# A change to a kernel

A Trainium2 kernel in raw Bass. Each change is traced through the code before it is run; then its result is given, and at the end why.

## The inputs

From the reference program:

~~~python
kernel_name = 'mk_hybrid_d1_jaxref_r4_de6e15'
~~~

The reference program's inputs, by name, type and shape:

~~~text
L0_attn_a_x: float32 [8, 512, 256]
L0_attn_a_ln1_g: float32 [256]
L0_attn_a_ln1_b: float32 [256]
L0_attn_a_ln2_g: float32 [256]
L0_attn_a_ln2_b: float32 [256]
L0_attn_a_rms_w: float32 [256]
L0_attn_a_in_proj_w: float32 [256, 512]
L0_attn_a_conv_w: float32 [256, 4]
L0_attn_a_conv_b: float32 [256]
L0_attn_a_x_proj_w: float32 [256, 96]
L0_attn_a_dt_proj_w: float32 [64, 256]
L0_attn_a_dt_proj_b: float32 [256]
L0_attn_a_A_log: float32 [256, 16]
L0_attn_a_D_param: float32 [256]
L0_attn_a_out_proj_w: float32 [256, 256]
L0_attn_a_ffn_w1: float32 [256, 1024]
L0_attn_a_ffn_b1: float32 [1024]
L0_attn_a_ffn_w2: float32 [1024, 256]
L0_attn_a_ffn_b2: float32 [256]
L0_attn_b_w_att_val: float32 [16, 16, 16]
L0_attn_b_wv_w: float32 [256, 256]
L0_attn_b_wv_b: float32 [256]
L0_attn_b_out_w: float32 [256, 256]
L0_attn_b_out_b: float32 [256]
L0_ffn_wf: float32 [256, 256]
L0_ffn_uf: float32 [256, 256]
L0_ffn_bf: float32 [256]
L0_ffn_wi: float32 [256, 256]
L0_ffn_ui: float32 [256, 256]
L0_ffn_bi: float32 [256]
L0_ffn_wc: float32 [256, 256]
L0_ffn_uc: float32 [256, 256]
L0_ffn_bc: float32 [256]
L0_ffn_wo: float32 [256, 256]
L0_ffn_uo: float32 [256, 256]
L0_ffn_bo: float32 [256]
L0_ffn_in_c: float32 [256]
~~~

## The kernel

This version passes the check below. Parts that the changes do not touch are left out, as marked.

~~~python
import numpy as np
import concourse.bass as bass
from concourse import mybir
from contextlib import ExitStack
F32 = mybir.dt.float32
BF16 = mybir.dt.bfloat16
ALU = mybir.AluOpType
ACT = mybir.ActivationFunctionType
AXIS = mybir.AxisListType
P = 128
D = 256
NB, L = 8, 512
NT = L // P
NF = D // P
NS = 16
SG = 4
EB = P // SG
NJ = D // EB
TAPS = 4
RANK = 64
HID = 4 * D
NH, HD = 16, 16
HU = NH // 2
VW = 32
EPS = 1e-5
VEC = {}
# ... lines 27 to 29 left out
NVEC = sum(w for _, w in VEC.values())
ROWS = ["ln1_g", "ln1_b", "ffn_b2", "bo"]
ATT_ROWS = ["wv_b", "out_b"]
OPS = {
# ... lines 34 to 41 left out
def marks(after):
    for mark in after:
        if isinstance(mark, list):
            yield from marks(mark)
        elif mark is not None:
            yield mark
def op(name, *operands, **modes):
    return name, operands, modes
def size(ap):
    return int(np.prod(ap.shape[1:]))
# ... lines 52 to 67 left out
    def __init__(self, queue, issues, after, sem, by):
        self.queue, self.issues, self.after, self.sem, self.by = queue, issues, after, sem, by
    def start(self):
        return max([self.queue.free] + [Queue.due.get(m, 0.0) for m in marks(self.after)])
# ... lines 72 to 96 left out
    def __init__(self, sem, slow=1.0, least=0.0):
        self.sem, self.count, self.passed, self.steps, self.least = sem, 0, {}, [], least
        self.free, self.slow = 0.0, slow
    def waits(self, after):
        need = {}
        for mark in marks(after):
            s, v = mark
            if v > self.passed.get(s, 0):
                need[s] = max(need.get(s, 0), v)
        return list(need.items())
    def do(self, issue, *after):
        return Step(self, [issue], after, self, 1)
    def quiet(self, issue, *after):
        return Step(self, [issue], after, None, 0)
    def group(self, issues, *after):
        return Step(self, issues, after, self, 1)
    def emit(self, eng):
        for need, issue, sem, by in self.steps:
            for s, v in need:
                eng.wait_ge(s, v)
            name, operands, modes = issue
            ins = OPS[name](eng)(*operands, **modes)
            if sem is not None:
                ins.then_inc(sem, by)
class Arrival:
    issued, free = 0.0, 0.0
    def __init__(self, sem):
        self.sem, self.count = sem, 0
    def load(self, queue, out, in_, *after):
        return Step(queue, [op("dma_start", out, in_)], after, self, 16)
class Ring:
    def __init__(self, items):
        self.items = [(x, None) for x in items]
    def take(self):
        return self.items.pop(0)
    def give(self, item, *marks):
        self.items.append((item, list(marks)))
WAIT = "wait"
def grab(ring):
    while not ring.items:
        yield WAIT
    return ring.take()
def until(there):
    while not there():
        yield WAIT
class Stream:
    def __init__(self, steps):
        self.steps, self.step, self.over, self.handicap = steps, WAIT, False, 0.0
    def go(self, mark=None):
        try:
            self.step = self.steps.send(mark)
        except StopIteration:
            self.over = True
# ... lines 150 to 168 left out
def build(nc, t_in, out):
    ctx = ExitStack()
    with ctx:
        sem = lambda name: ctx.enter_context(nc.semaphore(name))
        Queue.due, Arrival.issued, Arrival.free = {}, 0.0, 0.0
        pe, act, dve, sp = (Queue(sem(n)) for n in ("pe_done", "act_done", "dve_done", "sp_done"))
        pool = Queue(sem("pool_done"), 2.05, 950.0)
        arrive = lambda name: Arrival(sem(name))
        ARENA = 53180
        arena = ctx.enter_context(nc.sbuf_tensor("arena", [P, ARENA], F32))
# ... lines 179 to 193 left out
        psum = ctx.enter_context(nc.psum_tensor("psum", [P, 8, L], F32))
        bank = lambda i: psum[:, i, :]
        dram = lambda name, shape, dt: nc.dram_tensor(name, shape, dt, kind="Internal").ap()
# ... lines 197 to 199 left out
        part_dram = [dram(f"parts{i}", (2, 3, D, L), BF16) for i in range(2)]
# ... lines 201 to 220 left out
        row = lambda name: rows[:, ROWS.index(name), :]
        over_tiles = lambda r: r.unsqueeze(1).to_broadcast([P, NT, D])
# ... lines 223 to 232 left out
        xc = [sb(NF, L) for _ in range(2)]
# ... lines 234 to 243 left out
        dd_out = sb(NF, 2, L)
        NSLOT = 6
        ddb = sb(NSLOT, 2, L)
        bcb = [sb(2, 2, L) for _ in range(2)]
# ... lines 248 to 254 left out
        on = sb(NT, HU * HD)
# ... lines 256 to 267 left out
        cuo = sb(NT, D)
        x2 = [sb(NT, D) for _ in range(3)]
        x_ring = Ring([sb(NT * D) for _ in range(4)])
        tmp2 = Ring([sb(NT * D) for _ in range(3)])
# ... lines 272 to 274 left out
        parts = [sb(3, NF, L, dt=BF16) for _ in range(2)]
# ... lines 276 to 278 left out
        tok = lambda v: v.rearrange("p (t d) -> p t d", t=NT)
        feat = lambda v: v.rearrange("p (f t) -> p f t", f=NF)
        load = w_small.load
# ... lines 282 to 286 left out
        small_ready = load(sp, rows, t_in["rows"].partition_broadcast(P)).now()
# ... lines 288 to 306 left out
        def start_state(*after):
            z = pool.do(op("memset", c_state, 0.0), *after).now()
            for f in range(NF):
                z = pool.do(op("tensor_scalar", c_state[:, f, :], c_state[:, f, :], col("in_c", f), None, ALU.add), z, small_ready).now()
            return z
        def normalise(src, dst, ready, which, free=None):
            st, m, r = stats[which], mv[which], rstd[which]
            for t in range(NT):
                a = yield dve.do(op("bn_stats", st[:, t, :], src[:, t, :]), ready)
            for t in range(NT):
                b_ = yield dve.do(op("bn_aggr", m[:, t, :], st[:, t, :]), a)
            c = yield dve.do(op("tensor_scalar", r.unsqueeze(2), m[:, :, 1:2], EPS, None, ALU.add), b_)
            c = yield pool.do(op("tensor_tensor", r, r, neg_half, ALU.pow), c, minus_half)
            for t in range(NT):
                d_ = yield dve.do(op("tensor_scalar", dst[:, t, :], src[:, t, :], m[:, t, 0:1], r[:, t:t + 1],
                                                           ALU.subtract, ALU.mult), c, free)
            return d_
        def turn(src, f, ready, to, free):
            return pe.group([op("transpose", to[:, t * P:(t + 1) * P], src[:, t, f * P:(f + 1) * P], ident)
                             for t in range(NT)], ready, free, small_ready)
        def product(outs, *after):
            for o, terms in outs:
                for k, (l, r) in enumerate(terms):
                    issue = op("matmul", o, l, r, start=k == 0, stop=k == len(terms) - 1)
                    done = yield (pe.do if k == len(terms) - 1 else pe.quiet)(issue, *after)
            return done
        def halves(v):
            return v.rearrange("p (u d) -> p u d", u=2)
        def token_halves():
            return [slice(0, 2), slice(2, 4)]
        def token_product(ps, tiles, lhsT, rhs, *after):
            return product([(halves(ps)[:, t - tiles.start, :], [(lhsT[:, k, t * P:(t + 1) * P], rhs[:, k, :]) for k in range(NF)])
                            for t in range(tiles.start, tiles.stop)], *after)
        def gate_step(b, x_new, ready, x_give, banks, tmp, state, xwo_arrive, xwo_out):
# ... lines 341 to 360 left out
            for g, (fn, sc) in [(1, (ACT.Tanh, 0.5)), (2, (ACT.Tanh, 1.0)), (0, (ACT.Tanh, 0.5))]:
                gt, free = yield from grab(tmp)
                for f in range(NF):
                    ps, ps_free = yield from grab(banks)
                    w = slice(g * D + f * P, g * D + (f + 1) * P)
                    mm = yield from product([(ps, [(wx[:, k, w], feat(xrT)[:, k, :]) for k in range(NF)]
                                              + [(uh[:, k, w], c_state[:, k, :]) for k in range(NF)])],
                                            xrT_done, ps_free, gate_ready, state["c"])
                    bias = half_bias[:, 2 * g + f:2 * g + f + 1] if g < 2 else col("bc", f)
                    done = yield act.do(op("activation", feat(gt)[:, f, :], ps, fn, bias=bias, scale=sc), mm, free, made_bias)
                    banks.give(ps, done)
                gates.append((gt, done))
                if g == 2:
                    (gi, i_ok), (gc, c_ok) = gates
                    d_ = yield dve.do(op("scalar_tensor_tensor", feat(gi), feat(gi), 1.0, feat(gc), ALU.add, ALU.mult), i_ok, c_ok)
                    tmp.give(gc, d_)
            tmp.give(xrT, mm)
            gf, f_ok = gates[2]
            a = yield dve.do(op("scalar_tensor_tensor", feat(gf), feat(gf), 1.0, c_state, ALU.add, ALU.mult), f_ok, state["c"])
            s = yield dve.do(op("tensor_tensor", gf, gf, gi, ALU.add), a, d_)
            state["c"] = yield dve.do(op("tensor_scalar", c_state, feat(gf), 0.5, None, ALU.mult), s, mm)
            for gt in (gf, gi):
                tmp.give(gt, state["c"])
        y_banks = [bank(0), bank(1)]
        banks1 = Ring([bank(i) for i in range(2, 8)])
        zeros = pool.do(op("memset", c_state, 0.0)).now()
        cleared = [act.do(op("activation", x, c_state[:, 0, :], ACT.Copy), zeros).now() for x, _ in banks1.items]
        banks1.items = [(x, [m]) for (x, _), m in zip(banks1.items, cleared)]
        state = {"c": start_state(cleared), "sent": []}
        bc_sent, bc_in = [arrive(f"bc_out{i}") for i in range(2)], [arrive(f"bc_in{i}") for i in range(2)]
        dd_sent, dd_in = arrive("dd_out"), [arrive(f"dd_in{i}") for i in range(NSLOT)]
        x_sent = [arrive(f"x_sent{i}") for i in range(2)]
        xwo_sent = [arrive(f"xwo_sent{i}") for i in range(2)]
        S = {"xc": {}, "sz": {}, "xh": {}, "xb2": {}, "dd": {}, "bc": {}, "y_free": [None] * NF, "scans": 0, "yT": {}, "du": {}, "fed": [], "scanned": [], "z": {}, "xi": {}, "convs": 0, "dd_read": {},
             "bc_read": {}, "xi_free": None, "dbc_free": None, "dd_out_free": None, "xc_free": [None, None],
             "sz_free": [None, None], "xh_free": [None, None], "ddb_free": [None] * NSLOT, "bcb_free": [None, None],
             "x_sent": {}, "bc_src": {}, "dd_src": {}, "bcb_freed": [-1, -1],
             "dd_loads": 0, "dd_used": 0, "backs": 0, "back_loads": 0, "outs": 0, "x_back_free": None, "xh_read": {}, "xh_back_free": None, "gates": 0}
        xh_sent = [arrive(f"xh_sent{i}") for i in range(4)]
        back_in = arrive("back_in")
        def back_loads():
            for b in range(NB):
                yield from until(lambda: b in S["xh"] and S["backs"] == b)
                yield back_in.load(sp, x_back, t_in["x"][b].rearrange("(t p) d -> p t d", p=P), S["x_back_free"])
                S["x_back"] = yield back_in.load(sp, xh_back, xh_dram[b % 4].rearrange("t p d -> p t d"), S["xh"][b], S["xh_back_free"])
                S["xh_read"][b] = S["x_back"]
                S["back_loads"] = b + 1
        def x_fetches():
            for b in range(1, NB):
                yield from until(lambda: b - 1 in S["xh"])
                x_loads[b] = yield load_x(b, S["xh"][b - 1])
        def mamba_front(b):
            i = b % 2
            yield from until(lambda: b in x_loads)
            x_ok = x_loads[b]
            xn_ok = yield from normalise(x_front, x_front, x_ok, 0)
            h, f2 = yield from grab(tmp)
            h0_ok = yield from normalise(x_front, tok(h), xn_ok, 0, f2)
            hg_ok = yield pool.do(op("tensor_tensor", tok(h), tok(h), over_tiles(row("ln1_g")), ALU.mult), h0_ok, small_ready)
            h_ok = yield pool.do(op("tensor_tensor", tok(h), tok(h), over_tiles(row("ln1_b")), ALU.add), hg_ok)
            xh_ok = yield pool.do(op("tensor_tensor", x_front, x_front, tok(h), ALU.add), h_ok)
            S["xh"][b] = yield xh_sent[b % 4].load(sp, xh_dram[b % 4].rearrange("t p d -> p t d"), x_front, xh_ok, S["xh_read"].get(b - 4))
            mT, f3 = yield from grab(tmp)
            for t in range(NT):
                q = yield dve.do(op("tensor_tensor_reduce", out=tok(mT)[:, t, :], in0=tok(h)[:, t, :], in1=tok(h)[:, t, :],
                                    scale=1.0, scalar=0.0, op0=ALU.mult, op1=ALU.add,
                                    accum_out=rstd[0][:, t:t + 1]), h_ok, f3)
            q = yield dve.do(op("tensor_scalar", rstd[0], rstd[0], 1.0 / D, EPS, ALU.mult, ALU.add), q)
            q = yield pool.do(op("tensor_tensor", rstd[0], rstd[0], neg_half, ALU.pow), q)
            for t in range(NT):
                m_ok = yield dve.do(op("tensor_scalar", tok(h)[:, t, :], tok(h)[:, t, :], rstd[0][:, t:t + 1], None, ALU.mult),
                                    q, xh_ok)
            for f in range(NF):
                ps, pf = yield from grab(banks1)
                turned = yield turn(tok(h), f, m_ok, ps, pf)
                mT_ok = yield act.do(op("activation", feat(mT)[:, f, :], ps, ACT.Copy, scale=col("rms_w", f)), turned, q)
                banks1.give(ps, mT_ok)
            tmp.give(h, turned)
            for part in range(2):
                if part == 0:
                    yield from until(lambda: S["convs"] >= b)
                else:
                    yield from until(lambda: S["outs"] >= b - 1)
                for f in range(NF):
                    ps, pf = yield from grab(banks1)
                    mm = yield from product([(ps, [(w_in[:, k, part * D + f * P:part * D + (f + 1) * P], feat(mT)[:, k, :])
                                                   for k in range(NF)])], mT_ok, pf, mamba_ready)
                    if part == 0:
                        xi_ok = ok = yield act.do(op("activation", xi_pad[:, f, TAPS - 1:], ps, ACT.Copy), mm, S["xi_free"], zero_pad)
                    else:
                        z_ok = ok = yield act.do(op("activation", sz[i][:, f, :], ps, ACT.Copy, scale=0.5), mm, S["sz_free"][i])
                    banks1.give(ps, ok)
            tmp.give(mT, mm)
            S["z"][b], S["xi"][b] = z_ok, xi_ok
        def mamba_middle(b):
# ... lines 456 to 458 left out
            for f in range(NF):
                w = lambda k, f=f: conv_half[:, f * TAPS + k:f * TAPS + k + 1]
                c_ok = yield dve.do(op("tensor_scalar", feat(cv)[:, f, :], xi_pad[:, f, TAPS - 1:], w(TAPS - 1),
                                                                  conv_half[:, 8 + f:9 + f], ALU.mult, ALU.add), xi_ok, fc, made_conv)
                for k in range(TAPS - 1):
                    c_ok = yield dve.do(op("scalar_tensor_tensor", feat(cv)[:, f, :], xi_pad[:, f, k:k + L], w(k),
                                                                                  feat(cv)[:, f, :], ALU.mult, ALU.add), c_ok)
            S["xi_free"] = c_ok
            S["convs"] = b + 1
            th, tz = dd_out[:, :, 0, :], dd_out[:, :, 1, :]
            th_ok = yield act.do(op("activation", th, feat(cv), ACT.Tanh), c_ok, S["dd_out_free"])
            tz_ok = yield act.do(op("activation", tz, sz[i], ACT.Tanh), z_ok, S["dd_out_free"])
            xc_ok = yield dve.do(op("scalar_tensor_tensor", xc[i], th, 1.0, feat(cv), ALU.add, ALU.mult), th_ok, S["xc_free"][i])
            tmp_middle.give(cv, xc_ok)
            S["sz"][b] = yield dve.do(op("scalar_tensor_tensor", sz[i], tz, 1.0, sz[i], ALU.add, ALU.mult), tz_ok)
            ps, pf = yield from grab(banks1)
            nr = RANK + 2 * NS
            mm = yield from product([(ps[0:nr, :], [(w_xp[:, k, :], xc[i][:, k, :]) for k in range(NF)])], xc_ok, pf)
            dbc_ok = yield act.do(op("activation", dbc[0:nr, :], ps[0:nr, :], ACT.Copy), mm, S["dbc_free"])
            banks1.give(ps, dbc_ok)
            sent = yield bc_sent[i].load(sp, bc_dram[i], dbc[RANK:nr, :], dbc_ok, S["bc_read"].get(b - 2))
            src = bc_dram[i].rearrange("(c s q g) t -> s q c g t", c=2, s=SG, q=2)
            S["bc_src"][b] = (src, sent)
            v, fv = yield from grab(tmp_middle)
            for f in range(NF):
                ps, pf = yield from grab(banks1)
                mm = yield from product([(ps, [(w_dt[0:RANK, f * P:(f + 1) * P], dbc[0:RANK, :])])], dbc_ok, pf)
                v_ok = yield act.do(op("activation", feat(v)[:, f, :], ps, ACT.Identity, bias=col("dt_b", f)), mm, fv)
                banks1.give(ps, v_ok)
            S["dbc_free"] = [mm, sent]
            u, fu = yield from grab(tmp_middle)
            ln, w_ = dd_out[:, :, 0, :], dd_out[:, :, 1, :]
            a_ok = yield dve.do(op("scalar_tensor_tensor", u, v, -1.0, v, ALU.mult, ALU.min), v_ok, fu)
            u_ok = yield act.do(op("activation", u, u, ACT.Exp), a_ok)
            w_ok = yield dve.do(op("tensor_scalar", w_, feat(u), 1.0, -1.0, ALU.add, ALU.add), u_ok, S["sz"][b])
            ln_ok = yield act.do(op("activation", ln, feat(u), ACT.Ln, bias=1.0), u_ok, xc_ok)
            r_ok = yield dve.do(op("tensor_tensor", w_, feat(u), w_, ALU.subtract), w_ok)
            s_ok = yield dve.do(op("tensor_tensor", ln, ln, w_, ALU.add), r_ok, ln_ok)
            d_ok = yield dve.do(op("scalar_tensor_tensor", ln, feat(v), 0.0, ln, ALU.max, ALU.add), s_ok)
            tmp_middle.give(u, r_ok, ln_ok)
            tmp_middle.give(v, d_ok)
            S["du"][b] = du_ok = yield pool.do(op("tensor_tensor", dd_out[:, :, 1, :], dd_out[:, :, 0, :], xc[i], ALU.mult), d_ok)
            sent = yield dd_sent.load(sp, dd_dram[i].rearrange("(f p) c t -> p f c t", p=P), dd_out, d_ok, du_ok, S["dd_read"].get(b - 2))
            S["dd_out_free"] = sent
            S["dd_src"][b] = sent
        def bc_spread():
            for b in range(NB):
                for q in range(2):
                    yield from until(lambda: b in S["bc_src"] and S["bcb_freed"][q] == b - 1)
                    src, sent = S["bc_src"][b]
                    for s in range(SG):
                        got = yield bc_in[q].load(sp, bcb[q][s * EB:(s + 1) * EB], src[s, q].partition_broadcast(EB), sent,
                                                  S["bcb_free"][q])
                    S["bc"][b, q] = got
                    S["bc_read"].setdefault(b, []).append(got)
        def dd_spread():
            for n in range(NB * NJ):
                b, j, place = n // NJ, n % NJ, n % NSLOT
                yield from until(lambda: n < S["dd_used"] + NSLOT and b in S["dd_src"])
                for s in range(SG):
                    got = yield dd_in[place].load(sp, ddb[s * EB:(s + 1) * EB, place, :, :],
                                                  dd_dram[b % 2][j * EB:(j + 1) * EB], S["dd_src"][b], S["ddb_free"][place])
                S["dd"][b, j] = got
                S["dd_read"].setdefault(b, []).append(got)
        def scan_feed(b):
            for f in range(NF):
                for q in range(2):
                    for jj in range(NJ // NF):
                        j = f * (NJ // NF) + jj
                        place = (b * NJ + j) % NSLOT
                        yield from until(lambda: (b, j) in S["dd"] and (b, q) in S["bc"])
                        hb, fh = yield from grab(hb_ring)
                        bx_ok = yield pool.do(op("tensor_tensor", hb, ddb[:, place, 1:2, :].to_broadcast([P, 2, L]),
                                                 bcb[q][:, 0, :, :], ALU.mult), S["dd"][b, j], S["bc"][b, q], fh)
                        dA, fa = yield from grab(dA_ring)
                        for g in range(2):
                            ai = j * SG + 2 * q + g
                            dA_ok = yield act.do(op("activation", dA[:, g, :], ddb[:, place, 0, :], ACT.Exp,
                                                    scale=A_neg[:, ai:ai + 1]), S["dd"][b, j], fa, made_A)
                        if q == 1:
                            S["ddb_free"][place] = [dA_ok, bx_ok]
                            S["dd_used"] += 1
                        S["fed"].append((dA, dA_ok, hb, bx_ok))
        def mamba_scan(b):
            i = b % 2
            for f in range(NF):
                for q in range(2):
                    held = []
                    for jj in range(NJ // NF):
                        yield from until(lambda: S["fed"])
                        dA, dA_ok, hb, bx_ok = S["fed"].pop(0)
                        for g in range(2):
                            h_ok = yield dve.do(op("tensor_tensor_scan", hb[:, g, :], dA[:, g, :], hb[:, g, :], 0.0,
                                                   ALU.mult, ALU.add), dA_ok, bx_ok)
                        dA_ring.give(dA, h_ok)
                        hc_ok = yield dve.do(op("tensor_tensor", hb, hb, bcb[q][:, 1, :, :], ALU.mult), h_ok)
                        held.append((hb, hc_ok))
                    if f == NF - 1:
                        S["bcb_free"][q], S["bcb_freed"][q] = hc_ok, b
                    S["scanned"].append((b, f, q, held))
        def mamba_sum(b):
            i = b % 2
            for f in range(NF):
                for q in range(2):
                    yield from until(lambda: S["scanned"])
                    _, _, _, held = S["scanned"].pop(0)
                    y_ok = yield pe.group([op("matmul", y_banks[f][jj * EB:(jj + 1) * EB, :], sel, hb[:, g, :],
                                              start=(q == 0 and g == 0), stop=(q == 1 and g == 1))
                                           for g in range(2) for jj, (hb, _) in enumerate(held)],
                                          [m for _, m in held], S["y_free"][f], small_ready)
                    for hb, _ in held:
                        hb_ring.give(hb, y_ok)
                a = yield dve.do(op("scalar_tensor_tensor", xc[i][:, f, :], xc[i][:, f, :], col("D", f), y_banks[f],
                                    ALU.mult, ALU.add), y_ok, S["du"][b])
                S["y_free"][f] = a
                S["yT"][b] = yield dve.do(op("tensor_tensor", xc[i][:, f, :], xc[i][:, f, :], sz[i][:, f, :], ALU.mult), a)
            S["sz_free"][i] = S["yT"][b]
            S["scans"] = b + 1
        def mamba_back(b):
# ... lines 578 to 580 left out
            for tiles in token_halves():
                ps, pf = yield from grab(banks1)
                mm = yield from token_product(ps, tiles, xc[i], w_out, S["yT"][b], pf)
                x1_ok = yield dve.do(op("tensor_tensor", xh_back[:, tiles, :], halves(ps), xh_back[:, tiles, :], ALU.add), mm, loaded)
                banks1.give(ps, x1_ok)
            S["xc_free"][i] = mm
            S["outs"] = b + 1
            h2, f2 = yield from grab(tmp_back)
            h2_ok = yield from normalise(xh_back, tok(h2), x1_ok, 1, f2)
            xb2_ok = yield pool.do(op("tensor_tensor", x_back, x_back, over_tiles(row("ffn_b2")), ALU.add), loaded)
            s_ok = yield pool.do(op("tensor_tensor", x_back, x_back, xh_back, ALU.add), x1_ok, xb2_ok)
            S["xh_back_free"] = [s_ok, h2_ok]
            hT, f3 = yield from grab(tmp_back)
            for f in range(NF):
                ps, pf = yield from grab(banks1)
                turned = yield turn(tok(h2), f, h2_ok, ps, pf)
                hT_ok = yield act.do(op("activation", feat(hT)[:, f, :], ps, ACT.Identity, scale=col("ln2_g", f),
                                        bias=col("ln2_b", f)), turned, f3)
# ... lines 599 to 603 left out
            nh = HID // P
            r, fr = yield from grab(tmp_back)
            r_free = [fr, fr]
            def second(c, r_ok):
                for t in range(NT):
                    done = yield (pe.do if t == NT - 1 else pe.quiet)(
                        op("matmul", halves(acc[t // 2][0])[:, t % 2, :], feat(r)[:, c % 2, t * P:(t + 1) * P], w2[:, c, :],
                           start=(c == 0 and t % 2 == 0), stop=(c == nh - 1), skip_group_check=True), r_ok, acc[0][1], acc[1][1])
                r_free[c % 2] = done
# ... lines 613 to 624 left out
            for tiles, (ps, _) in zip(token_halves(), acc):
                x_ok = yield dve.do(op("tensor_tensor", x_back[:, tiles, :], halves(ps), x_back[:, tiles, :], ALU.add), mm2, s_ok)
                banks1.give(ps, x_ok)
            sent = yield x_sent[i].load(sp, x_dram[0][b].rearrange("t p d -> p t d"), x_back, x_ok)
            S["x_sent"][b] = sent
            S["x_new"] = x_ok
        def fronts():
            for b in range(NB):
                yield from mamba_front(b)
        def middles():
            for b in range(NB):
                yield from until(lambda: b in S["z"])
                yield from mamba_middle(b)
        def feeds():
            for b in range(NB):
                yield from scan_feed(b)
        def scans():
            for b in range(NB):
                yield from mamba_scan(b)
        def sums():
            for b in range(NB):
                yield from mamba_sum(b)
        def backs():
            for b in range(NB):
                yield from until(lambda: S["scans"] > b)
                yield from mamba_back(b)
                yield from until(lambda: S["backs"] > b)
        def gates():
            for b in range(NB):
                yield from until(lambda: b in S["x_sent"])
                def give(mark):
                    S["backs"], S["x_back_free"] = b + 1, [mark, S["x_sent"][b]]
                yield from gate_step(b, x_back, S["x_new"], give, banks1, tmp_gate, state, xwo_sent, xwo_dram[0])
                S["gates"] = b + 1
        def final_state(banks, *after):
            for tiles in token_halves():
                ps, pf = yield from grab(banks)
                mm = yield from token_product(ps, tiles, c_state, uo, state["c"], pf)
                done = yield dve.do(op("tensor_tensor", cuo[:, tiles, :], halves(ps),
                                       row("bo").unsqueeze(1).to_broadcast([P, 2, D]), ALU.add), mm, *after)
                banks.give(ps, done)
            state["cuo"], state["c_read"] = done, mm
        def first_final_state():
            yield from until(lambda: S["gates"] == NB and early)
            yield from final_state(banks1, early)
        qk_rows = {"q": [0, 0, 1, 1, 0, 2], "k": [0, 1, 0, 1, 2, 0]}
        nrow = 6 * HD
        NU = 2 * NB
        x2_in, xwo_in = [arrive(f"x2_in{i}") for i in range(2)], [arrive(f"xwo_in{i}") for i in range(2)]
        part_sent = [arrive(f"part_sent{i}") for i in range(2)]
        qk_in = [arrive(f"qk_in{i}") for i in range(3)]
        nm_sent, nm_in = arrive("max_sent"), [arrive(f"max_in{i}") for i in range(3)]
        x3_sent = [arrive(f"x3_sent{i}") for i in range(2)]
        xwo2_sent = [arrive(f"xwo2_sent{i}") for i in range(2)]
        first_sent = state["sent"]
        early = []
        everything = []
        T = {"x2": {}, "x2_free": [early] * 3, "parts_free": [early, early], "v": {}, "v_free": [early] * 2,
             "qk_free": [early] * 3, "qk": {}, "part": {}, "part_read": {}, "nm": {}, "nm_free": everything,
             "nm_read": {}, "ot_free": [everything] * 2, "on_free": everything, "oT_free": everything, "mx_free": [everything] * 2,
             "x3": {}, "x_sent": {}, "rden_free": everything, "x_loaded": {}, "ready": {}, "out_loaded": {},
             "v_used": 0, "scored": [], "shifted": [], "weights": [], "ots": [], "exps": 0, "gates": 0, "ends": 0}
        def counts(queues, arrivals):
            return [(x.sem, x.count) for x in queues] + [(a.sem, a.count) for a in arrivals]
        def prepare():
            yield from until(lambda: S["scans"] == NB)
            early.extend(counts([act, dve, pool, pe], [*x_in, *xh_sent, dd_sent, *dd_in, *bc_sent, *bc_in]))
            T["y_banks"] = list(early)
            yield w_att.load(sp, w_v, kn(t_in["w_v"]), early)
            yield w_att.load(sp, att_rows, t_in["att_rows"].partition_broadcast(P), early)
            yield w_att.load(sp, w_o, kn(t_in["w_o"]), early)
            T["ready"]["w"] = yield w_att.load(sp, w_q, t_in["w_q"].rearrange("p (f m) -> p f m", f=NF), early)
            for i in range(2):
                v_set = yield pool.do(op("memset", v_sb[i], 0.0), early)
                T["ready"]["v"] = yield pool.do(op("memset", v_sb[i][:, :, :, HD:HD + 1], 1.0), v_set)
            for i in range(3):
                T["ready"]["ones"] = yield dve.do(op("memset", kp[i][nrow:nrow + 3], 1.0), early)
        def x2_fetches(first, last):
            yield from until(lambda: early)
            for b in range(first, last):
                xs, fs = yield from grab(x_ring)
                xw, fw = yield from grab(x_ring)
                xs_ok = yield x2_in[b % 2].load(sp, tok(xs), x_dram[0][b].rearrange("t p d -> p t d"), fs, early, S["x_sent"][b])
                xw_ok = yield xwo_in[b % 2].load(sp, tok(xw), xwo_dram[0][b].rearrange("t p d -> p t d"), fw, early, first_sent[b])
                T["x_loaded"][b] = xs, xs_ok, xw, xw_ok
        weave(fronts(), backs(), dd_spread(), gates(), feeds(), scans(), sums(), middles(),
              x2_fetches(0, 2), first_final_state(), bc_spread(), x_fetches(), back_loads(), prepare())
        everything.extend(counts([act, dve, pool, pe], [*x_sent, *xwo_sent]))
        state["sent"] = []
        cuo_ok = state["cuo"]
        att_ready, v_set, k_ones = T["ready"]["w"], T["ready"]["v"], T["ready"]["ones"]
        max_banks, st_banks, pv_banks, banks2 = (Ring([]) for _ in range(4))
        max_banks.items = [(x, T["y_banks"]) for x in y_banks]
        banks2.items, st_banks.items, pv_banks.items = banks1.items[0:3], banks1.items[3:5], banks1.items[5:6]
        p_ring.items = [(x, everything) for x, _ in p_ring.items]
        tmp2.items = [(x, early) for x, _ in tmp2.items]
        tmp3.items = [(x, everything) for x, _ in tmp3.items]
        def second_start():
            z = yield pool.do(op("memset", c_state, 0.0), state["c_read"])
            for f in range(NF):
                z = yield pool.do(op("tensor_scalar", c_state[:, f, :], c_state[:, f, :], col("in_c", f), None, ALU.add), z)
            state["c"], T["started"] = z, True
        def attend_front(b):
            i, i3 = b % 2, b % 3
            yield from until(lambda: b in T["x_loaded"])
            xs, xs_ok, xw, xw_ok = T["x_loaded"][b]
            a = yield pool.do(op("tensor_tensor", tok(xw), tok(xw), cuo, ALU.add), xw_ok, cuo_ok)
            a = yield act.do(op("activation", xw, xw, ACT.Tanh), a)
            x2_ok = yield pool.do(op("tensor_tensor", x2[i3], tok(xs), tok(xw), ALU.add), a, xs_ok, T["x2_free"][i3])
            x_ring.give(xs, x2_ok)
            x_ring.give(xw, x2_ok)
            xa, fa = yield from grab(tmp2)
            xa_ok = yield from normalise(x2[i3], tok(xa), x2_ok, 0, fa)
            T["x2"][b] = yield pool.do(op("tensor_tensor", x2[i3], x2[i3], over_tiles(att_rows[:, 1, :]), ALU.add), xa_ok, att_ready)
            xaT, fx = yield from grab(tmp2)
            for f in range(NF):
                ps, pf = yield from grab(banks2)
                turned = yield turn(tok(xa), f, xa_ok, ps, pf)
                k_ok = yield dve.do(op("tensor_copy", feat(xaT)[:, f, :], ps), turned, fx)
                banks2.give(ps, k_ok)
            tmp2.give(xa, turned)
            q, fq = yield from grab(tmp2)
            for f in range(NF):
                ps, pf = yield from grab(banks2)
                mm = yield from product([(ps, [(w_q[:, f, :], feat(xaT)[:, f, :])])], k_ok, pf, att_ready)
                q_ok = yield act.do(op("activation", feat(q)[:, f, :], ps, ACT.Copy), mm, fq)
                banks2.give(ps, q_ok)
            for tiles in token_halves():
                ps, pf = yield from grab(banks2)
                mm = yield from token_product(ps, tiles, feat(xaT), w_v, k_ok, pf)
                for t in range(tiles.start, tiles.stop):
                    v_ok = yield dve.do(op("tensor_tensor", v_sb[i][:, t, :, 0:HD],
                                           halves(ps)[:, t - tiles.start, :].rearrange("p (h e) -> p h e", e=HD),
                                           att_rows[:, 0, :].rearrange("p (h e) -> p h e", e=HD), ALU.add),
                                        mm, att_ready, v_set, T["v_free"][i])
                banks2.give(ps, v_ok)
            T["v"][b] = v_ok
            for n, (src, ok) in enumerate([(q, q_ok), (xaT, k_ok)]):
                pt = parts[n]
                r, fr = yield from grab(tmp2)
                a = yield dve.do(op("tensor_copy", pt[:, 0, :, :], feat(src)), ok, T["parts_free"][n])
                a = yield pool.do(op("tensor_tensor", feat(r), feat(src), pt[:, 0, :, :], ALU.subtract), a, fr)
                a = yield dve.do(op("tensor_copy", pt[:, 1, :, :], feat(r)), a)
                a = yield pool.do(op("tensor_tensor", pt[:, 2, :, :], feat(r), pt[:, 1, :, :], ALU.subtract), a)
                tmp2.give(r, a)
                tmp2.give(src, a, mm)
                sent = None
                for c in range(3):
                    sent = yield part_sent[i].load(sp, part_dram[i][n, c].rearrange("(f p) t -> p f t", p=P), pt[:, c], a, T["part_read"].get(b - 2))
                T["parts_free"][n] = sent
            T["part"][b] = sent
        def fetches():
            for u in range(NU):
                yield from until(lambda: u // 2 in T["part"] and u < T["exps"] + 3)
                b, f, s = u // 2, u % 2, u % 3
                for n, (name, dst) in enumerate([("q", qp[s]), ("k", kp[s])]):
                    for r, c in enumerate(qk_rows[name]):
                        got = yield qk_in[s].load(sp, dst[r * HD:(r + 1) * HD],
                                                  part_dram[b % 2][n, c, f * P:(f + 1) * P, :].rearrange("(h e) t -> e h t", e=HD),
                                                  T["part"][b], T["qk_free"][s])
                T["qk"][u] = got
                if f == 1:
                    T["part_read"][b] = [T["qk"][u - 1], got]
        def attend_scores(u):
            s = u % 3
            for h in range(HU):
                for t in range(NT):
                    ps, pf = yield from grab(max_banks)
                    mm = yield from product([(ps, [(qp[s][0:nrow, h, t * P:(t + 1) * P], kp[s][0:nrow, h, :])])], T["qk"][u], pf)
                    T["scored"].append((ps, mm))
        def attend_max(u):
            s, m = u % 3, mx[u % 2]
            for n in range(HU * NT):
                yield from until(lambda: T["scored"])
                ps, mm = T["scored"].pop(0)
                m_ok = yield dve.do(op("tensor_reduce", m[:, n:n + 1], ps, AXIS.X, ALU.max), mm, T["mx_free"][u % 2])
                max_banks.give(ps, m_ok)
            ps, pf = yield from grab(max_banks)
            n = HU * NT
            turned = yield pe.do(op("transpose", ps[0:n, 0:P], m, ident), m_ok, pf)
            T["mx_free"][u % 2] = turned
            a = yield dve.do(op("tensor_scalar", nm[0:n, :], ps[0:n, 0:P], -1.0, None, ALU.mult), turned, T["nm_free"])
            max_banks.give(ps, a)
            for c in range(3):
                a = yield dve.do(op("tensor_copy", nm_parts[0:n, c, :], nm[0:n, :]), a, T["nm_free"])
                if c < 2:
                    a = yield dve.do(op("tensor_tensor", nm[0:n, :], nm[0:n, :], nm_parts[0:n, c, :], ALU.subtract), a)
            sent = yield nm_sent.load(sp, max_dram[u % 2].rearrange("c r t -> r c t"), nm_parts[0:n], a, T["nm_read"].get(u - 2))
            T["nm_free"] = sent
            T["nm"][u] = yield nm_in[s].load(sp, qp[s][nrow:nrow + 3, :, :], max_dram[u % 2].rearrange("c (h r) t -> c h (r t)", h=HU), sent)
            T["nm_read"][u] = T["nm"][u]
        def attend_exp(u):
            s = u % 3
            for q in range(2):
                for kt in range(NT):
                    held = []
                    for h in range(q * 4, q * 4 + 4):
                        st, sf = yield from grab(st_banks)
                        mm = yield from product([(st, [(kp[s][0:nrow + 3, h, kt * P:(kt + 1) * P], qp[s][0:nrow + 3, h, :])])],
                                                T["nm"][u], T["qk"][u], k_ones, sf)
                        T["shifted"].append((st, mm))
            T["qk_free"][s] = mm
            T["exps"] = u + 1
        def attend_exp2(u):
            for n in range(2 * NT):
                held = []
                for _ in range(4):
                    yield from until(lambda: T["shifted"])
                    st, mm = T["shifted"].pop(0)
                    pt, pf = yield from grab(p_ring)
                    p_ok = yield act.do(op("activation", pt, st, ACT.Exp, scale=HD ** -0.5), mm, pf)
                    st_banks.give(st, p_ok)
                    held.append((pt, p_ok))
                T["weights"].append(held)
# ... lines 839 to 857 left out
        def attend_end(u):
# ... lines 859 to 861 left out
            for tiles in token_halves():
# ... lines 863 to 868 left out
                for t in range(tiles.start, tiles.stop):
                    on_ok = yield dve.do(op("tensor_tensor", on[:, t, :].rearrange("p (h e) -> p h e", e=HD),
                                            p5[:, t - tiles.start, :, 0:HD],
                                            rden[:, t, :].unsqueeze(2).to_broadcast([P, HU, HD]), ALU.mult), r_ok, T["on_free"])
                banks2.give(ps, on_ok)
            T["ot_free"][u % 2] = turned
# ... lines 875 to 877 left out
            T["on_free"] = turned
            oT_ok = yield act.do(op("activation", oT[:, f, :], ps, ACT.Copy), turned, T["oT_free"] if f == 0 else None)
            banks2.give(ps, oT_ok)
            if f == 0:
                T["oT_half"] = oT_ok
                return
            i3 = b % 3
            for tiles in token_halves():
                ps, pf = yield from grab(banks2)
                mm = yield from token_product(ps, tiles, oT, w_o, oT_ok, T["oT_half"], pf)
                x3_ok = yield dve.do(op("tensor_tensor", x2[i3][:, tiles, :], halves(ps), x2[i3][:, tiles, :], ALU.add), mm, T["x2"][b])
                banks2.give(ps, x3_ok)
            T["oT_free"] = mm
            T["x3"][b] = x3_ok
            T["x_sent"][b] = yield x3_sent[b % 2].load(sp, x_dram[1][b].rearrange("t p d -> p t d"), x2[i3], x3_ok)
        def second_gate(b):
            def give(mark):
                T["x2_free"][b % 3] = [mark, T["x_sent"][b]]
            yield from gate_step(b, x2[b % 3], T["x3"][b], give, banks2, tmp3, state, xwo2_sent, xwo_dram[1])
        def attend_fronts():
            for b in range(NB):
                yield from until(lambda: T["v_used"] >= b - 1 and T["gates"] >= b - 2)
                yield from attend_front(b)
        def attend_all_scores():
            for u in range(NU):
                yield from until(lambda: u in T["qk"])
                yield from attend_scores(u)
        def attend_maxes():
            for u in range(NU):
                yield from attend_max(u)
        def attend_exps():
            for u in range(NU):
                yield from until(lambda: u in T["nm"])
                yield from attend_exp(u)
        def attend_exps2():
            for u in range(NU):
                yield from attend_exp2(u)
        def attend_all_values():
            for u in range(NU):
                yield from until(lambda: T["ends"] >= u - 1)
                yield from attend_values(u)
        def attend_ends():
            for u in range(NU):
                yield from until(lambda: T["ots"])
                yield from attend_end(u)
                T["ends"] = u + 1
        def second_gates():
            for b in range(NB):
                yield from until(lambda: b in T["x3"] and "started" in T)
                yield from second_gate(b)
                T["gates"] = b + 1
        out_sent = [arrive(f"out_sent{i}") for i in range(2)]
        out_in = [arrive(f"out_in{i}") for i in range(NB)]
        def out_fetches():
            yield from until(lambda: T["ends"] == NU)
            over = counts([act, dve, pool, pe], [*part_sent, *qk_in, *nm_in])
            for b in range(NB):
                yield from until(lambda: len(state["sent"]) > b)
                yield out_in[b].load(sp, out_x[b], x_dram[1][b].rearrange("t p d -> p t d"), over, T["x_sent"][b])
                T["out_loaded"][b] = yield out_in[b].load(sp, out_xwo[b], xwo_dram[1][b].rearrange("t p d -> p t d"), over,
                                                          state["sent"][b])
        def out_step(b):
            loaded = T["out_loaded"][b]
            a = yield (pool if b % 3 == 2 else dve).do(op("tensor_tensor", out_xwo[b], out_xwo[b], cuo, ALU.add), loaded, state["cuo"])
            a = yield act.do(op("activation", out_xwo[b], out_xwo[b], ACT.Tanh), a)
            a = yield dve.do(op("tensor_tensor", out_x[b], out_x[b], out_xwo[b], ALU.add), a)
            yield out_sent[b % 2].load(sp, out[b].rearrange("(t p) d -> p t d", p=P), out_x[b], a)
# ... lines 945 to 947 left out
        weave(*(out_step(b) for b in range(NB)))
        finals = [(a.sem, a.count) for a in [*out_sent, *xh_sent, *x_sent, *xwo_sent, dd_sent, *bc_sent, *x3_sent, *xwo2_sent, nm_sent, *part_sent]]
        block = ctx.enter_context(nc.Block())
        @block.sync
        def _(e):
            sp.emit(e)
            for s, v in sp.waits(finals):
                e.wait_ge(s, v)
        @block.scalar
        def _(e):
            act.emit(e)
        @block.vector
        def _(e):
            dve.emit(e)
        @block.gpsimd
        def _(e):
            pool.emit(e)
        @block.tensor
        def _(e):
            pe.emit(e)
def kernel(**inputs):
# ... lines 969 to 986 left out
    sel = np.tile(np.eye(EB, dtype=np.float32), (SG, 1))
# ... lines 988 to 997 left out
    for name, v in arrays.items():
        feed[f"{name}_dram"] = np.ascontiguousarray(v)
        t_in[name] = nc.dram_tensor(f"{name}_dram", v.shape, F32, kind="ExternalInput").ap()
    out = nc.dram_tensor("out_dram", (NB, L, D), F32, kind="ExternalOutput").ap()
# ... lines 1002 to 1005 left out
~~~

## The check

Each version is built for the chip and then run in the instruction-level simulator with its race detector on. The run must end, and the outputs must be finite and agree with the reference within bounds. A version can fail by a data race, a semaphore race, a deadlock, NaN or inf, wrong values, a read of memory that it has not written, or a refusal by the build. The simulator fills memory that was never written with NaN and refuses most reads of bytes that still belong to an earlier tile.

## Change 1, to the kernel above

~~~diff
--- before.py
+++ after.py
@@ -416,8 +416,9 @@
             xn_ok = yield from normalise(x_front, x_front, x_ok, 0)
             h, f2 = yield from grab(tmp)
             h0_ok = yield from normalise(x_front, tok(h), xn_ok, 0, f2)
-            hg_ok = yield pool.do(op("tensor_tensor", tok(h), tok(h), over_tiles(row("ln1_g")), ALU.mult), h0_ok, small_ready)
-            h_ok = yield pool.do(op("tensor_tensor", tok(h), tok(h), over_tiles(row("ln1_b")), ALU.add), hg_ok)
+            front_engine = dve if b == 0 else pool
+            hg_ok = yield front_engine.do(op("tensor_tensor", tok(h), tok(h), over_tiles(row("ln1_g")), ALU.mult), h0_ok, small_ready)
+            h_ok = yield front_engine.do(op("tensor_tensor", tok(h), tok(h), over_tiles(row("ln1_b")), ALU.add), hg_ok)
             xh_ok = yield pool.do(op("tensor_tensor", x_front, x_front, tok(h), ALU.add), h_ok)
             S["xh"][b] = yield xh_sent[b % 4].load(sp, xh_dram[b % 4].rearrange("t p d -> p t d"), x_front, xh_ok, S["xh_read"].get(b - 4))
             mT, f3 = yield from grab(tmp)
@@ -497,7 +498,7 @@
             d_ok = yield dve.do(op("scalar_tensor_tensor", ln, feat(v), 0.0, ln, ALU.max, ALU.add), s_ok)
             tmp_middle.give(u, r_ok, ln_ok)
             tmp_middle.give(v, d_ok)
-            S["du"][b] = du_ok = yield pool.do(op("tensor_tensor", dd_out[:, :, 1, :], dd_out[:, :, 0, :], xc[i], ALU.mult), d_ok)
+            S["du"][b] = du_ok = yield (dve if b == 0 else pool).do(op("tensor_tensor", dd_out[:, :, 1, :], dd_out[:, :, 0, :], xc[i], ALU.mult), d_ok)
             sent = yield dd_sent.load(sp, dd_dram[i].rearrange("(f p) c t -> p f c t", p=P), dd_out, d_ok, du_ok, S["dd_read"].get(b - 2))
             S["dd_out_free"] = sent
             S["dd_src"][b] = sent
@@ -551,7 +552,7 @@
                             h_ok = yield dve.do(op("tensor_tensor_scan", hb[:, g, :], dA[:, g, :], hb[:, g, :], 0.0,
                                                    ALU.mult, ALU.add), dA_ok, bx_ok)
                         dA_ring.give(dA, h_ok)
-                        hc_ok = yield dve.do(op("tensor_tensor", hb, hb, bcb[q][:, 1, :, :], ALU.mult), h_ok)
+                        hc_ok = yield (pool if jj == 0 and q == 0 and f == 0 else dve).do(op("tensor_tensor", hb, hb, bcb[q][:, 1, :, :], ALU.mult), h_ok)
                         held.append((hb, hc_ok))
                     if f == NF - 1:
                         S["bcb_free"][q], S["bcb_freed"][q] = hc_ok, b
@@ -726,11 +727,12 @@
             state["c"], T["started"] = z, True
         def attend_front(b):
             i, i3 = b % 2, b % 3
+            front_engine = dve if b == 0 else pool
             yield from until(lambda: b in T["x_loaded"])
             xs, xs_ok, xw, xw_ok = T["x_loaded"][b]
-            a = yield pool.do(op("tensor_tensor", tok(xw), tok(xw), cuo, ALU.add), xw_ok, cuo_ok)
+            a = yield front_engine.do(op("tensor_tensor", tok(xw), tok(xw), cuo, ALU.add), xw_ok, cuo_ok)
             a = yield act.do(op("activation", xw, xw, ACT.Tanh), a)
-            x2_ok = yield pool.do(op("tensor_tensor", x2[i3], tok(xs), tok(xw), ALU.add), a, xs_ok, T["x2_free"][i3])
+            x2_ok = yield front_engine.do(op("tensor_tensor", x2[i3], tok(xs), tok(xw), ALU.add), a, xs_ok, T["x2_free"][i3])
             x_ring.give(xs, x2_ok)
             x_ring.give(xw, x2_ok)
             xa, fa = yield from grab(tmp2)
@@ -749,6 +751,21 @@
                 mm = yield from product([(ps, [(w_q[:, f, :], feat(xaT)[:, f, :])])], k_ok, pf, att_ready)
                 q_ok = yield act.do(op("activation", feat(q)[:, f, :], ps, ACT.Copy), mm, fq)
                 banks2.give(ps, q_ok)
+            for n, src, ok in [(1, xaT, k_ok), (0, q, q_ok)]:
+                pt = parts[n]
+                def send(c, ok):
+                    return part_sent[i].load(sp, part_dram[i][n, c].rearrange("(f p) t -> p f t", p=P), pt[:, c], ok, T["part_read"].get(b - 2))
+                r, fr = yield from grab(tmp2)
+                a = yield dve.do(op("tensor_copy", pt[:, 0, :, :], feat(src)), ok, T["parts_free"][n])
+                yield send(0, a)
+                a = yield front_engine.do(op("tensor_tensor", feat(r), feat(src), pt[:, 0, :, :], ALU.subtract), a, fr)
+                a = yield dve.do(op("tensor_copy", pt[:, 1, :, :], feat(r)), a)
+                yield send(1, a)
+                a = yield front_engine.do(op("tensor_tensor", pt[:, 2, :, :], feat(r), pt[:, 1, :, :], ALU.subtract), a)
+                T["parts_free"][n] = yield send(2, a)
+                tmp2.give(r, a)
+            tmp2.give(q, a)
+            T["part"][b] = T["parts_free"][0]
             for tiles in token_halves():
                 ps, pf = yield from grab(banks2)
                 mm = yield from token_product(ps, tiles, feat(xaT), w_v, k_ok, pf)
@@ -759,20 +776,7 @@
                                         mm, att_ready, v_set, T["v_free"][i])
                 banks2.give(ps, v_ok)
             T["v"][b] = v_ok
-            for n, (src, ok) in enumerate([(q, q_ok), (xaT, k_ok)]):
-                pt = parts[n]
-                r, fr = yield from grab(tmp2)
-                a = yield dve.do(op("tensor_copy", pt[:, 0, :, :], feat(src)), ok, T["parts_free"][n])
-                a = yield pool.do(op("tensor_tensor", feat(r), feat(src), pt[:, 0, :, :], ALU.subtract), a, fr)
-                a = yield dve.do(op("tensor_copy", pt[:, 1, :, :], feat(r)), a)
-                a = yield pool.do(op("tensor_tensor", pt[:, 2, :, :], feat(r), pt[:, 1, :, :], ALU.subtract), a)
-                tmp2.give(r, a)
-                tmp2.give(src, a, mm)
-                sent = None
-                for c in range(3):
-                    sent = yield part_sent[i].load(sp, part_dram[i][n, c].rearrange("(f p) t -> p f t", p=P), pt[:, c], a, T["part_read"].get(b - 2))
-                T["parts_free"][n] = sent
-            T["part"][b] = sent
+            tmp2.give(xaT, a, mm)
         def fetches():
             for u in range(NU):
                 yield from until(lambda: u // 2 in T["part"] and u < T["exps"] + 3)
@@ -905,6 +909,7 @@
         def attend_maxes():
             for u in range(NU):
                 yield from attend_max(u)
+            st_banks.items += max_banks.items
         def attend_exps():
             for u in range(NU):
                 yield from until(lambda: u in T["nm"])
~~~

### Trace

**Step 1. The hunks.**
- Front: for b = 0 the two ln1 ops on `tok(h)` move from pool to dve.
- Middle: for b = 0 the `du` product, `dd_out[:, :, 1, :]` from `xc[0]`, moves to dve.
- Scan: for jj = q = f = 0, in every batch, `hb *= bcb[0][:, 1]` moves from dve to pool.
- `attend_front`: for b = 0 the `xw` and `x2` adds move to dve.
- `attend_front`: the parts block moves ahead of the v product. The order becomes k, then q, and each part is sent separately through `part_sent[i]`. The gives of `q` and `xaT` change.
- `attend_maxes`: at its end both max banks join `st_banks`.

**Step 2. Front on dve.** `hg_ok` waits `h0_ok, small_ready`, and `h_ok` waits `hg_ok`, so the same-engine read-after-write has its semaphore. The Trainium skill's Vector page says the DRAIN alone does not make that safe. Both inputs start at partition 0 in SBUF. Pool's `xh_ok` waits `h_ok`, now a dve mark. The DVE reduce also waits `h_ok`, and the scaling of h waits `xh_ok`. No reader of h loses a producer.

**Step 3. du on dve for b = 0.** It reads `dd_out[:, :, 0, :]`, whose last writer is `d_ok`, and waits it. It overwrites `w_`, whose last reader is `s_ok`, already waited by `d_ok`. `xc_ok` precedes `ln_ok`, hence `s_ok`. The store waits `d_ok, du_ok`. The in-place update of `xc[0]` in `mamba_sum` waits `S["du"][0]`. At b = 1 Tanh into `dd_out` waits `dd_out_free`, the store's mark. All users take the mark, whichever queue made it.

**Step 4. Scan product on pool: hb.** Pool waits `h_ok`, the second of two scans, and writes hb in place. `held` stores its pool mark, and the PE group waits `[m for _, m in held]`, so pool's 0 and dve's 1, 2, 3 are all waited. hb returns only with `y_ok`. The operands are SBUF, legal for pool. Each core reads the partitions that it wrote, so the warning about cross-core reads on Pool does not bite. The read of `bcb[0]` follows from the bx op's wait on `S["bc"][b, 0]`.

**Step 5. Who protects bcb[0]?** `S["bcb_free"][0]` is set at f = 1, q = 0, with the `hc_ok` of the last jj, a dve mark. The pool read at f = 0, jj = 0 is not in that mark directly. Could the next batch's load overwrite `bcb[0]` first?
NJ = 8, so each (f, q) has four trips: f0q0 is 0–3, f0q1 4–7, f1q0 8–11. The mark is dve's product 11. Its scan waits `bx_ok` of trip 11, a pool mark. If the pool product of trip 0 is placed before bx 11 on pool, the pool count covers it.
The feed grabs hb before each bx. With fewer than twelve hb slots, trip 11 needs a slot from trips 0–3, whose `fh` is a PE mark that waited the pool product. Independently, bx 11 follows the grab of dA for trip 10. With at most nine dA slots, trip 1's dA has come back, so trip 0's product was already placed.
The ring sizes are left out. Each hb or dA is 1024 words per partition in an arena of 53180 that also holds `xc`, `sz`, weights and six ddb slots, so twelve of one and ten of the other together would be 22 of 52 KiB-words. That is unlikely but not excluded. The chain then reads: pool product, bx 11, scan 11, product 11, load. It holds for b = 0, 3 and 7 alike; at b = 7 the later reuse also waits `early`, which contains the pool count.

**Step 6. Attend adds on dve.** For b = 0 the add waits `xw_ok, cuo_ok`; Tanh waits it; the `x2` add waits `a, xs_ok, T["x2_free"][0]` (= `early`). `x_ring.give` passes the new mark to the later loads. The normalise waits `x2_ok`. Ordering is complete.

**Step 7. tmp2, three slots.** xa and xaT are taken, xa is given with `turned`, then q is taken. r takes the third slot for n = 1, is given, and is taken again for n = 0. Two stay held plus one r, so no starvation. r's first writer waits `fr`; for n = 0 that is n = 1's final subtract, which read r after the dve copy did. `tmp2.give(q, a)` uses the final n = 0 subtract, behind the copy and first subtract that read q. PE never reads q. `tmp2.give(xaT, a, mm)`: xaT's vector readers were n = 1's copy and subtract, earlier in the chain or on the same queue as `a`; its PE readers end at the v product `mm`. Nothing escapes.

**Step 8. pt buffers.** Copy to `pt[:, 0]` waits `parts_free[n]`, the third send of the previous batch. Writers of `pt[:, 1]` and `pt[:, 2]` chain from it. Send 0 waits the first copy, send 1 the second, send 2 the last subtract. Each send reads only its own c, and the next writes touch others. `send` is called inside its iteration, so n and pt are current.

**Step 9. part_sent counts.** For b = 0, `part_sent[0]`: k sends reach 16, 32, 48; q sends 64, 80, 96. `parts_free[1]` = 48, `parts_free[0]` = 96, and `T["part"][0]` = 96 covers all six. Can q's increments meet the wait for 48? The skill warns that two DMAs sharing a semaphore can fill each other's count, and completion is not FIFO. The earlier layout had the same shape: 48 for q with k's three sends behind it, then 96, waited by dve in the next batch. The mirrored counts add no new kind of wait; sends merely start sooner. On silicon the hazard remains, so a residue of risk stays here. Batch 1 uses `part_sent[1]`; batch 2 returns to the first after step 10's read marks, so 96 is complete before 112.

**Step 10. Earlier evaluation of `T["part_read"].get(b - 2)`.** If it were absent at b = 2, the wait would vanish. `attend_fronts` holds b until `v_used >= b - 1`; `v_used` is set in a left-out part. Its use guards the two-slot `v_free[i]`, meaning batch b - 2's values are issued. Those need its exps, hence `u in T["nm"]` and both fetches, so `part_read[b - 2]` exists at entry, not only at the end. For b = 0, 1 None is right. Moving the call within the front changes nothing.

**Step 11. Bank hand-over.** After u = 15's max, every score has been popped, so `attend_all_scores` has no grab left. The transposed bank was given with the dve read mark `a`, the other with `m_ok`. Both items sit in `max_banks`, then in `st_banks`. PE's next matmul waits `sf` and has start=True over [128, 512], one full bank. Both lists name the banks, but no printed line grabs `max_banks` afterwards; 945–947 and `attend_values` are left out. The read by Exp then returns the bank with `p_ok`.

**Step 12. Deadlock.** Every wait uses a mark returned by an already placed step, so moved steps cannot wait on later ones. `weave` itself is left out, but no `until` condition changed.

**Step 13. Weighing.** No certain fault appears. The riskiest new access is pool's read of `bcb[0][:, 1]`, closed by scan 11's `dA_ok, bx_ok` wait given modest rings. The early sends and shared banks come next, and both have their marks. The forecast is that the version passes.

Verdict before the run: it passes the check (chance of passing: 86 in 100).

### Result

The version failed with a semaphore race.

~~~text
SemaphoreRace: DVE (I-5391) waits for semaphore $136 part_sent0 >= 48, which can be met by SP (I-686) (incremented it to 16), SP (I-688) (incremented it to 32), SP (I-690) (incremented it to 48) and also by SP (I-692) (incremented it to 64), SP (I-694) (incremented it to 80), SP (I-696) (incremented it to 96): on hardware the wait may pass after either.
~~~

## Trying a fix

Step 9 raises this hazard but leaves it open. The DVE wait is batch 1's first copy into `parts[1]`. SP I-686, I-688 and I-690 are batch 0's k sends, and I-692 to I-696 its q sends, which nothing orders behind them. `parts_free[1]` must carry the full 96.

~~~diff
--- before.py
+++ after.py
@@ -766,5 +766,5 @@
                 tmp2.give(r, a)
             tmp2.give(q, a)
-            T["part"][b] = T["parts_free"][0]
+            T["part"][b] = T["parts_free"][1] = T["parts_free"][0]
             for tiles in token_halves():
                 ps, pf = yield from grab(banks2)
~~~

Each batch now leaves both buffers the final mark, 96 after batch 0, so no wait stops between k and q. Batch 2's increments follow `part_read[0]`, whose fetches waited for 96. The q sends precede the next front, so no cycle arises, and no semaphore or space is added. The remaining risk is a hidden fault in the bank hand-over or the later schedule, which the stopped run may not have reached. Chance of passing: 83 in 100.

The patched version passed the check.

The run confirms that carrying 96 into `parts_free[1]` clears the reported wait; the patched version was not run on a chip. The patch cures the fault but adds more order than needed: the next copy into `parts[1]` also waits for q's stores, which read `parts[0]`, so that overlap is given up. The early sends stay. The passing run contains the scan product's move and the bank hand-over, and the check found no fault in either; the ring sizes on which step 5 leans are left out of the print.

## Why change 1 failed

Unless earlier waits already show that the count was reached, a wait for a count of DMA increments is safe only if each increment beyond that count is ordered after the wait or after the increments it counted; the message applies that rule. The Trainium skill's DMA page gives the ground: issue order is not completion order. A run on the chip could go wrong, since DVE could overwrite `parts[1]` while a k store still reads it.

The first kernel waited 48 of 96 too, for `parts[0]`. No printed line orders k's stores after that wait or after q's increments. Possibly the schedule put batch 1's copy behind a DVE maximum that depends on 96 through PE and `qk_in`, so that all six stores had landed before the wait. `weave` decides this, it is left out, and no run shows it.

The trace in hindsight. Step 9 went wrong. It asked the right question, "Can q's increments meet the wait for 48?", cited the skill's warning, and then closed on "The earlier layout had the same shape" and "sends merely start sooner". It assumed that a pass of the old layout covered the new order, without finding what had ordered the old wait.

The printed code showed enough to doubt that: the diff moves the block, and with it batch 1's wait, ahead of the v product, so any order borrowed from other work could be lost. Step 13 ranked the early sends but dismissed them with "both have their marks", which drops step 9's own admission that "On silicon the hazard remains".

Step 5's "22 of 52 KiB-words" has the right figures under a wrong unit name: they count units of 1024 words, 22528 of 53180 words. Step 12 checked cycles only, so it could not catch this. The patched version shows that the early sends can stay once no wait stops at an intermediate count.

To carry over. When a change moves or splits DMAs that share a completion semaphore, check each wait for a value below the total in flight, and name what orders the later increments after that wait or after the increments that it counts. A pass of the old order does not supply it.
